# A change to a kernel

A Trainium2 kernel in Tile for eight cores. Each change is traced through the code before it is run; then its result is given, and at the end why.

## The inputs

From the reference program:

~~~python
kernel_name = 'mk_conv_preact_d2_conv_nchw512_53fb84'
~~~

The reference program's inputs, by name, type and shape, before any split over the cores:

~~~text
x: bfloat16 [8, 512, 64, 64]
L0_conv_w_q: bfloat16 [512, 512]
L0_conv_w_off1: bfloat16 [64]
L0_conv_b_off1: bfloat16 [64]
L0_conv_w_off2: bfloat16 [2, 64]
L0_conv_w_kv: bfloat16 [1024, 512]
L0_conv_w_out: bfloat16 [512, 512]
L0_conv_b_out: bfloat16 [512]
L1_conv_conv_w: bfloat16 [32, 512]
L1_conv_conv_b: bfloat16 [32]
L1_conv_dw_w: bfloat16 [32, 1, 3, 3]
L1_conv_dw_b: bfloat16 [32]
L1_conv_fc1_w: bfloat16 [256, 1024]
L1_conv_fc1_b: bfloat16 [256]
L1_conv_fc2_w: bfloat16 [1024, 256]
L1_conv_fc2_b: bfloat16 [1024]
L1_conv_de_w: bfloat16 [32, 1, 3, 3]
L1_conv_de_b: bfloat16 [32]
L1_conv_out_w: bfloat16 [512, 32]
L1_conv_out_b: bfloat16 [512]
~~~

## The kernel

This version passes the check below. Parts that the changes do not touch are left out, as marked.

~~~python
import contextlib
import numpy as np
from concourse import mybir, bass
from concourse.libnrt import (
    PhysicalAddress,
    get_dma_mask_from_physical,
    logical_to_physical_core_id,
)
BF = mybir.dt.bfloat16
F32 = mybir.dt.float32
U32 = mybir.dt.uint32
ACT = mybir.ActivationFunctionType
OP = mybir.AluOpType
AX = mybir.AxisListType
POOL = mybir.EngineType.Pool
NC_ = 8
GROUPS = [list(range(8))]
def input_shard_spec():
    return {}
class Plan:
    caps = {"xc": 5, "S": 2, "P": 4, "Z": 1, "rz": 3, "O": 2, "att": 2, "W": 1, "fo": 4}
    hop = 0.2
    comm = 4.8
    def __init__(self, nb, step):
        self.ops, self.frees = {}, {}
        for b in range(nb):
            self.sample(b, nb)
        for kind in ("Sp", "Zp", "Zl", "Op", "On", "T3p"):
            seq = [n for n in self.ops if n[0] == kind]
            for a, c in zip(seq, seq[1:]):
                self.ops[c][2].append(a)
        self.succ = {n: [] for n in self.ops}
        for n, o in self.ops.items():
            for d in o[2]:
                self.succ[d].append(n)
        level = {}
        for n in reversed(self.topo()):
            o = self.ops[n]
            level[n] = o[1] + o[4] + self.hop + max([level[c] for c in self.succ[n]], default=0.0)
        self.prio = {n: n[1] * step - level[n] for n in self.ops}
    def topo(self):
        nd = {n: len(o[2]) for n, o in self.ops.items()}
        out = [n for n, k in nd.items() if k == 0]
        for n in out:
            for c in self.succ[n]:
                nd[c] -= 1
                if nd[c] == 0:
                    out.append(c)
        return out
    def add(self, n, engine, length, deps, take=None, post=0.0, until=()):
        self.ops[n] = [engine, length, list(deps), take, post]
        if take:
            self.frees[take, n] = list(until)
    def sample(self, b, nb):
        def o(kind, *a):
            return (kind, b) + a
        add, R4 = self.add, range(4)
        add(o("X"), "SP", 0.6, [], "xc", 3.0, [o("T3e", t) for t in R4])
        for m in R4:
            for jt in range(2):
                add(o("Sp", m, jt), "PE", 0.29, [], "S", 0.0, [o("Se", m, jt)])
                take = ("P", 0.0, [o("Op", m), o("Zp", m)]) if jt == 0 else ()
                add(o("Se", m, jt), "ACT", 0.904, [o("Sp", m, jt)], *take)
            both = [o("Se", m, 0), o("Se", m, 1)]
            add(o("Zp", m), "PE", 0.55, both, "Z", 0.0, [o("Zl", m)])
            add(o("Zl", m), "ACT", 1.16, [o("Zp", m)], "rz", 0.0, [o("On", m)])
            add(o("Op", m), "PE", 0.55, both, "O", 0.0, [o("On", m)])
            take = ("att", 0.0, [o("Wp", t) for t in R4]) if m == 0 else ()
            add(o("On", m), "DVE", 0.61, [o("Op", m), o("Zl", m)], *take)
        for t in R4:
            add(o("Wp", t), "PE", 1.07, [o("On", m) for m in R4], "O", 0.0, [o("We", t)])
            add(o("We", t), "DVE", 0.67, [o("Wp", t), o("X")])
            add(o("sq", t), "DVE" if t % 2 else "ACT", 0.62, [o("We", t)])
        deps = [o(k, t) for k in ("We", "sq") for t in R4] + ([("T3s", b - 2, 0)] if b > 1 else [])
        add(o("Ws"), "Pool", 0.2, deps, None, self.comm)
        add(o("H1a"), "DVE", 0.14, [o("Ws")])
        add(o("H1p"), "PE", 0.1, [o("H1a")], "W", 0.0, [o("H2y")])
        add(o("H1e"), "DVE", 0.48, [o("H1p")])
        add(o("H1n"), "ACT", 0.34, [o("H1e")])
        add(o("H1c"), "DVE", 0.28, [o("H1n")])
        add(o("H2p"), "PE", 0.1, [o("H1c")])
        add(o("H2y"), "DVE", 0.07, [o("H2p")])
        add(o("H2q"), "PE", 0.53, [o("H1c")], "W", 0.0, [o("H2e")])
        add(o("H2e"), "DVE", 0.66, [o("H2q"), o("H2y")])
        add(o("H3p"), "PE", 0.66, [o("H2e")], "W", 0.0, [o("H3e")])
        add(o("H3e"), "DVE", 0.36, [o("H3p")])
        add(o("H4p"), "PE", 0.14, [o("H3e")], "W", 0.0, [o("H4e")])
        add(o("H4e"), "DVE", 0.17, [o("H4p")])
        add(o("H5p"), "PE", 0.5, [o("H4e")], "W", 0.0, [o("H5e")])
        add(o("H5e"), "DVE", 0.14, [o("H5p")])
        add(o("H5s"), "Pool", 0.2, [o("H5e")] + ([("T3s", 6, 0)] if b == nb - 1 else []), None, self.comm)
        add(o("T2a"), "DVE", 1.13, [o("H5s")])
        add(o("T2p"), "PE", 0.2, [o("T2a")], "W", 0.0, [o("T2e")])
        add(o("T2e"), "DVE", 0.81, [o("T2p")])
        for t in R4:
            gate = [("H1a", b + 1)] if b + 1 < nb else []
            add(o("T3p", t), "PE", 0.45, [o("T2e")] + gate, "O", 0.0, [o("T3e", t)])
            add(o("T3e", t), "DVE", 0.67, [o("T3p", t)], "fo", 0.0, [o("T3s", t)])
            add(o("T3s", t), "Pool", 0.25, [o("T3e", t)], None, 2.4)
    def order(self):
        owner, left = {}, {}
        for key, until in self.frees.items():
            left[key] = len(until)
            for n in until:
                owner.setdefault(n, []).append(key)
        nd = {n: len(o[2]) for n, o in self.ops.items()}
        ready = [n for n, k in nd.items() if k == 0]
        earliest = dict.fromkeys(self.ops, 0.0)
        engine = dict.fromkeys(("PE", "ACT", "DVE", "Pool", "SP"), 0.0)
        rings = {r: [] for r in self.caps}
        freed, last, out = {}, {}, []
        while len(out) < len(self.ops):
            best = None
            for n in ready:
                eng, _, _, take, _ = self.ops[n]
                t = max(engine[eng], earliest[n])
                if take and len(rings[take]) >= self.caps[take]:
                    t0 = freed.get((take, rings[take][-self.caps[take]]))
                    if t0 is None:
                        continue
                    t = max(t, t0)
                if best is None or (t, self.prio[n]) < best[:2]:
                    best = (t, self.prio[n], n)
            t, _, n = best
            eng, length, _, take, post = self.ops[n]
            ready.remove(n)
            out.append(n)
            if take:
                rings[take].append(n)
            engine[eng] = end = t + length
            for key in owner.get(n, ()):
                last[key] = max(last.get(key, 0.0), end + post + self.hop)
                left[key] -= 1
                if left[key] == 0:
                    freed[key] = last[key]
            for c in self.succ[n]:
                lat = post + (self.hop if self.ops[c][0] != eng else 0.0 if c[0] == n[0] else 0.13)
                earliest[c] = max(earliest[c], end + lat)
                nd[c] -= 1
                if nd[c] == 0:
                    ready.append(c)
        self.end = max(engine.values())
        return out
def kernel(tc, ins, outs):
# ... lines 145 to 150 left out
    tabs = [nc.dram_tensor(f"tab{m}", [8192, 64], BF) for m in range(4)]
# ... lines 152 to 157 left out
    for jt in range(2):
        for p in range(128):
            j = jt * 128 + p
            basep[p, jt, 0] = (j // 16) * 64.0 / 15.0 - 0.5
            basep[p, jt, 1] = (j % 16) * 64.0 / 15.0 - 0.5
    base_full = np.broadcast_to(basep[:, :, None, None, :], (128, 2, 4, 2, 2)).reshape(128, 32).copy()
    base_d = nc.inline_tensor(base_full)
    goff = np.zeros((128, 2, 4, 2), np.float32)
# ... lines 166 to 174 left out
    ):
        pa = stack.enter_context(tc.sbuf_pool(name="pa", bufs=1))
        wrk = pa
        nc.scalar.preload_act_table_set("natural_log_exp_and_others")
        def psS():
            return ps.tile([128, 1024], F32, name="S", tag="S")
        def psO():
            return ps.tile([128, 512], F32, name="O", tag="O")
        def psZ():
            return ps.tile([128, 512], F32, name="Z", tag="Z", bufs=1)
        def psW():
            return ps.tile([128, 512], F32, name="W", tag="W", bufs=1)
        ident_f = pa.tile([128, 128], F32, name="ident_f")
        nc.scalar.dma_start(out=ident_f[:], in_=ident_d[:])
        blk_f = cst.tile([128, 128], F32, name="blk_f")
        nc.scalar.dma_start(out=blk_f[:], in_=blk_d[:])
        xf = cst.tile([128, 4, 4096], BF, name="xf")
        xs = x[bass.ds(pid, 1)].rearrange("b (k p) h w -> p (b k) (h w)", p=128)
        wq_n = pa.tile([128, 4, 512], BF, name="wq_n")
        for k in range(4):
            for h in range(2):
                nc.sync.dma_start(out=xf[:, k, h * 2048 : h * 2048 + 2048], in_=xs[:, k, h * 2048 : h * 2048 + 2048])
        nc.sync.dma_start(out=wq_n[:], in_=ins["L0_conv_w_q"].rearrange("(t p) c -> p t c", p=128))
        woff1 = pa.tile([128, 1], F32, name="woff1")
        boff1 = pa.tile([128, 1], F32, name="boff1")
        w2b = pa.tile([128, 4], F32, name="w2b")
# ... lines 201 to 210 left out
        base_t = pa.tile([128, 32], F32, name="base_t")
        nc.sync.dma_start(out=base_t[:], in_=base_d[:])
        goff_t = pa.tile([128, 16], F32, name="goff_t")
        nc.sync.dma_start(out=goff_t[:], in_=goff_d[:])
        wkv_n = pa.tile([128, 8, 512], BF, name="wkv_n")
        nc.sync.dma_start(out=wkv_n[:], in_=ins["L0_conv_w_kv"].rearrange("(t p) c -> p t c", p=128))
        wo_n = pa.tile([128, 4, 512], BF, name="wo_n")
        nc.sync.dma_start(out=wo_n[:], in_=ins["L0_conv_w_out"].rearrange("(t p) c -> p t c", p=128))
        convw_n = pa.tile([32, 512], BF, name="convw_n")
        nc.sync.dma_start(out=convw_n[:], in_=ins["L1_conv_conv_w"])
        outw_n = pa.tile([128, 4, 32], BF, name="outw_n")
# ... lines 222 to 224 left out
        f1_n = pa.tile([128, 2, 160], BF, name="f1_n")
# ... lines 226 to 228 left out
        f2a_n = pa.tile([128, 256], BF, name="f2a_n")
        f2b_n = pa.tile([32, 256], BF, name="f2b_n")
        nc.sync.dma_start(out=f2a_n[:], in_=ins["L1_conv_fc2_w"][bass.ds(n0, 128), :])
        nc.sync.dma_start(out=f2b_n[:], in_=ins["L1_conv_fc2_w"][bass.ds(n1, 32), :])
        mask = cst.tile([128, 1], F32, name="mask")
        nc.sync.dma_start(out=mask[:], in_=msk_d[bass.ds(pid, 1), :].rearrange("o p -> p o"))
        f2brow = cst.tile([128, 160], BF, name="f2brow")
# ... lines 236 to 238 left out
        dwb = cst.tile([32, 1], F32, name="dwb")
        nc.gpsimd.dma_start(out=dwb[:], in_=ins["L1_conv_dw_b"].unsqueeze(1))
        dww = pa.tile([128, 9], BF, name="dww")
# ... lines 242 to 245 left out
        dew = pa.tile([128, 9], BF, name="dew")
        outb = cst.tile([128, 4], F32, name="outb")
        bout = cst.tile([128, 4], F32, name="bout")
        f1b = cst.tile([128, 2], F32, name="f1b")
        convb = cst.tile([32, 1], F32, name="convb")
        deb = cst.tile([32, 1], BF, name="deb")
# ... lines 252 to 260 left out
        ident = cst.tile([128, 128], BF, name="ident")
        nc.vector.tensor_copy(ident[:], ident_f[:])
        blk2_f = cst.tile([128, 128], F32, name="blk2_f")
        nc.vector.tensor_scalar(blk2_f[:], blk_f[:], 1.0 / 4096.0, None, op0=OP.mult)
        ones = cst.tile([128, 64], BF, name="ones")
        nc.gpsimd.memset(ones[:], 1.0)
        wkvT = pa.tile([128, 4, 1024], BF, name="wkvT")
        woT = cst.tile([128, 4, 512], BF, name="woT")
        flip = [0]
        def evac(dst, src):
            flip[0] ^= 1
            if flip[0]:
                nc.vector.tensor_copy(dst, src)
            else:
                nc.scalar.copy(dst, src)
        def transpose_weight(dst, src, t0):
            pt = ps.tile([128, 2048], BF, name="TS", tag="S")
            for k in range(4):
                for t in range(4):
                    nc.tensor.transpose(
                        pt[:, k * 512 + t * 128 : k * 512 + t * 128 + 128],
                        src[:, t0 + t, k * 128 : k * 128 + 128],
                        ident[:],
                    )
# ... lines 285 to 290 left out
        for i in range(10):
            c0 = 512 * (i % 4) + (2048 if i >= 6 else 0)
            nc.tensor.matmul(warm[:], lhsT=ident[:], rhs=xf[:, 3, c0 : c0 + 512], start=True, stop=True)
        wqp = ps.tile([128, 2048], BF, name="TS", tag="S")
        for k in range(4):
# ... lines 296 to 299 left out
        NB = 5
        st_b = pa.tile([128, 4, NB, 6], F32, name="st_b")
        mv = cst.tile([128, 4, 2], F32, name="mv")
        sa = cst.tile([128, 4], F32, name="sa")
        sq = cst.tile([128, 4], F32, name="sq")
        ND = NB * 512
        for k in range(4):
            for s in range(NB):
                nc.vector.bn_stats(st_b[:, k, s, :], xf[:, k, s * 512 : s * 512 + 512])
            junk = pa.tile([128, 4096 - ND], BF, name="junk", bufs=1)
            nc.scalar.activation(junk[:], xf[:, k, ND:], ACT.Copy, accum_out=sa[:, k : k + 1])
            junk2 = pa.tile([128, 4096 - ND], BF, name="junk2", tag="junk", bufs=1)
            nc.scalar.activation(junk2[:], xf[:, k, ND:], ACT.Square, accum_out=sq[:, k : k + 1])
            nc.vector.bn_aggr(mv[:, k, :], st_b[:, k].rearrange("p s d -> p (s d)"))
        me = cst.tile([128, 2, 4], F32, name="me")
        tmp4 = cst.tile([128, 4], F32, name="tmp4")
        f = ND / 4096.0
        nc.vector.tensor_tensor(tmp4[:], mv[:, :, 0], mv[:, :, 0], op=OP.mult)
        nc.vector.tensor_tensor(tmp4[:], tmp4[:], mv[:, :, 1], op=OP.add)
        nc.vector.tensor_scalar(sa[:], sa[:], 1.0 / 4096.0, None, op0=OP.mult)
        nc.vector.tensor_scalar(sq[:], sq[:], 1.0 / 4096.0, None, op0=OP.mult)
        nc.vector.scalar_tensor_tensor(me[:, 0, :], mv[:, :, 0], f, sa[:], op0=OP.mult, op1=OP.add)
        nc.vector.scalar_tensor_tensor(me[:, 1, :], tmp4[:], f, sq[:], op0=OP.mult, op1=OP.add)
        def group_norm(me_ap, ab, eps, wrk):
            pg = psW()
            nc.tensor.matmul(pg[:, 0:8], lhsT=blk_f[:], rhs=me_ap, start=True, stop=True)
            gs = wrk.tile([128, 2, 4], F32, name="gs")
            nc.vector.tensor_copy(gs[:].rearrange("p a b -> p (a b)"), pg[:, 0:8])
            t1 = wrk.tile([128, 4], F32, name="t1")
            nc.vector.tensor_tensor(t1[:], gs[:, 0, :], gs[:, 0, :], op=OP.mult)
            nc.vector.scalar_tensor_tensor(t1[:], gs[:, 1, :], eps, t1[:], op0=OP.add, op1=OP.subtract)
            nc.scalar.activation(t1[:], t1[:], ACT.Ln)
            nc.scalar.activation(ab[:, 0, :], t1[:], ACT.Exp, scale=-0.5)
            nc.vector.scalar_tensor_tensor(ab[:, 1, :], gs[:, 0, :], -1.0, ab[:, 0, :], op0=OP.mult, op1=OP.mult)
            return gs
        ab1 = cst.tile([128, 2, 4], F32, name="ab1")
        cwT = cst.tile([128, 4, 32], BF, name="cwT")
        cb = cst.tile([128, 4], F32, name="cb")
        owp = cst.tile([128, 4, 512], BF, name="owp")
        f1a = cst.tile([128, 256], BF, name="f1a")
        f1e = cst.tile([32, 256], BF, name="f1e")
        f2T = cst.tile([128, 2, 160], BF, name="f2T")
        tap = pa.tile([128, 4], F32, name="tap")
        nc.gpsimd.memset(tap[:], 0.0)
        ktab = {(0, 0): 1, (1, 0): 2, (1, 1): 0}
        for dy in range(2):
            for dx in range(2):
                s = dy * 2 + dx
                for py in range(2):
                    for px in range(2):
                        if (py, dy) in ktab and (px, dx) in ktab:
                            ti = ktab[(py, dy)] * 3 + ktab[(px, dx)]
                            nc.gpsimd.tensor_copy(
# ... lines 353 to 355 left out
        diag = cst.tile([128, 9, 32], BF, name="diag")
# ... lines 357 to 363 left out
        cws = [cst.tile([128, 4, 64], BF, name=f"cws{i}") for i in range(2)]
        for i in range(2):
            nc.gpsimd.memset(cws[i][:], 0.0)
        ybz = [cst.tile([128, 1], F32, name=f"ybz{i}") for i in range(2)]
        for i in range(2):
            nc.gpsimd.memset(ybz[i][:], 0.0)
        ypad = [cst.tile([128, 10, 66], BF, name=f"ypad{i}") for i in range(2)]
        ystk = [cst.tile([128, 4, 32], BF, name=f"ystk{i}") for i in range(2)]
# ... lines 372 to 374 left out
        def prep_rest():
            pt = ps.tile([128, 512], BF, name="T", tag="W", bufs=1)
# ... lines 377 to 379 left out
            ow_rep = pa.tile([128, 4, 4, 32], BF, name="ow_rep")
            nc.vector.tensor_copy(ow_rep[:], outw_n[:].unsqueeze(2).broadcast_to([128, 4, 4, 32]))
            pt = ps.tile([128, 512], BF, name="T", tag="W", bufs=1)
            for t in range(4):
                nc.tensor.transpose(pt[:, t * 128 : t * 128 + 128], ow_rep[:, t].rearrange("p s c -> p (s c)"), ident[:])
            ow4 = pa.tile([128, 512], BF, name="ow4")
# ... lines 386 to 392 left out
            for ph in range(4):
                nc.vector.tensor_scalar(owp[:, ph, :], ow4[:], tap[:, ph : ph + 1], None, op0=OP.mult)
            pt = ps.tile([128, 512], BF, name="T", tag="W", bufs=1)
            for t in range(2):
                nc.tensor.transpose(pt[:, t * 128 : t * 128 + 128], f1_n[:, t, 0:128], ident[:])
                nc.tensor.transpose(pt[0:32, 256 + t * 128 : 256 + t * 128 + 128], f1_n[:, t, 128:160], ident[:])
            nc.vector.tensor_copy(f1a[:], pt[:, 0:256])
            nc.vector.tensor_scalar(f1e[:], pt[0:32, 256:512], mask[0:32, :], None, op0=OP.mult)
            pt = ps.tile([128, 512], BF, name="T", tag="W", bufs=1)
            for t in range(2):
# ... lines 403 to 407 left out
            nc.vector.tensor_copy(f2T[:, :, 0:128], ptv[:, :, 0:128])
            nc.vector.tensor_scalar(f2T[:, :, 128:160], ptv[:, :, 128:160], mask[:], None, op0=OP.mult)
            nc.vector.tensor_scalar(f2brow[:, 128:160], f2brow[:, 128:160], mask[:], None, op0=OP.mult)
        kvT = pa.tile([128, 2, 512], BF, name="kvT")
        kvf = pa.tile([128, 4, 256], BF, name="kvf")
        qcs = [cst.tile([128, 8, 512], BF, name=f"qc{m}") for m in range(4)]
        qts, gats = {}, {}
        def q_table(m, tbs, first=False):
            if 0 in tbs:
                qts[m] = pa.tile([128, 32, 128], BF, name="qt", bufs=4)
            qt = qts[m]
            tv = tabs[m][:].rearrange("(p t g) c -> p (t g c)", p=128, g=2)
            for tb in tbs:
                pS = psS()
                for t in range(8):
                    tt = tb * 8 + t
                    for k in range(4):
                        nc.tensor.matmul(
                            pS[:, t * 128 : t * 128 + 128],
                            lhsT=xf[:, k, tt::32],
                            rhs=wqs[:, k, m * 128 : m * 128 + 128],
                            start=(k == 0),
# ... lines 430 to 448 left out
                if tb % 2 or tb > 1:
                    lo, hi = (0 if tb == 1 else tb * 1024), tb * 1024 + 1024
                    nc.sync.dma_start(out=tv[:, lo:hi], in_=qt[:].rearrange("p t c -> p (t c)")[:, lo:hi])
        def q_gather(m):
            gat = pa.tile([128, 2, 2, 2, 3, 64], BF, name="gat", bufs=4)
            for jt in range(2):
                for g in range(2):
                    for r in range(2):
                        q = ((jt * 4 + m) * 2 + g) * 2 + r
                        nc.gpsimd.indirect_dma_start(
                            gat[:, jt, g, r].rearrange("p a c -> p (a c)"),
                            None,
                            tabs[m][:],
                            bass.IndirectOffsetOnAxis(ap=idx[:, q : q + 1], axis=0),
                        )
            gats[m] = gat
        def q_sum(m, jts=(0, 1)):
            gat = gats[m]
            for jt in jts:
                q0 = (jt * 4 + m) * 2
                wv = wc[:, q0 : q0 + 2].rearrange("p g r c -> p (g r) c").unsqueeze(3).broadcast_to([128, 4, 2, 64])
                pr = pa.tile([128, 2, 4, 64], BF, name="pr", bufs=2)
# ... lines 471 to 476 left out
                h2 = pa.tile([128, 2, 2, 64], BF, name="h2", bufs=2)
# ... lines 478 to 484 left out
        def q_feats(m):
            pt = ps.tile([128, 512], BF, name="T", tag="W", bufs=1)
            for jt in range(2):
                nc.tensor.transpose(
                    pt[:, jt * 128 : jt * 128 + 128], kvT[:, jt, m * 128 : m * 128 + 128], ident[:]
                )
            nc.vector.tensor_copy(kvf[:, m, :], pt[:, 0:256])
        qss = {}
        def q_turn(m, half):
            if half == 0:
                qss[m] = pa.tile([128, 8, 512], BF, name="qs", bufs=2)
            qv = qss[m][:].rearrange("c r (p t) -> c t (r p)", t=32)
            pt = ps.tile([128, 2048], BF, name="TS", tag="S")
            for tt in range(16):
                nc.tensor.transpose(pt[:, tt * 128 : tt * 128 + 128], qts[m][:, half * 16 + tt, :], ident[:])
            cp = nc.vector.tensor_copy if m % 2 else nc.scalar.copy
            for tb in range(2 * half, 2 * half + 2):
                cp(
                    qv[:, tb * 8 : tb * 8 + 8, :],
                    pt[:, (tb % 2) * 1024 : (tb % 2) * 1024 + 1024].rearrange("c (t p) -> c t p", t=8),
                )
        def q_send(m, cc):
            cc.remote_dma_broadcast_einops(qcs[m][:], qss[m][:], remote_sem=cc.sems[m], rearrange="R P S F -> S P R F")
        kv_mine = cst.tile([128, 4, 512], BF, name="kv_mine")
        kpart = pa.tile([128, 1024], F32, name="kpart")
        pkv = {}
        def kv_part(m):
# ... lines 512 to 514 left out
            if m == 2 or m == 3:
                pk = psS()
                ks = (0, 1, 2) if m == 2 else (3,)
            for jt in range(2):
                nc.tensor.matmul(
# ... lines 520 to 541 left out
            if m == 2:
                nc.scalar.mul(kpart[:], pk[:], 0.125)
            else:
                nc.vector.scalar_tensor_tensor(
                    kv_mine[:, :, 0:256],
# ... lines 547 to 552 left out
        wqs = pa.tile([128, 4, 512], BF, name="wqs")
        nm2 = pa.tile([128, 4, 2], BF, name="nm2")
        bqr = pa.tile([128, 4], F32, name="bqr")
        brep = pa.tile([128, 512], F32, name="brep")
        bq = pa.tile([128, 4], F32, name="bq")
        nmf = pa.tile([128, 4], F32, name="nmf")
        xds = xf[:].rearrange("p k (h w) -> p k h w", w=64)
        tg = pa.tile([128, 4, 256], F32, name="tg")
        with tc.manual_schedule():
            gs1 = group_norm(me[:].rearrange("p a b -> p (a b)"), ab1, 1e-5, pa)
            for i in range(5):
                nc.tensor.matmul(warm[:], lhsT=ident[:], rhs=xf[:, 3, i * 512 : i * 512 + 512], start=True, stop=True)
            for k in range(4):
                src = wqp[:, k * 512 : k * 512 + 512]
                if k >= 2:
                    nc.scalar.activation(wqs[:, k, :], src, ACT.Copy, scale=ab1[:, 0, k : k + 1])
                else:
                    nc.vector.tensor_scalar(wqs[:, k, :], src, ab1[:, 0, k : k + 1], None, op0=OP.mult)
            nc.vector.tensor_scalar(nmf[:], gs1[:, 0, :], -1.0, None, op0=OP.mult)
            nc.vector.tensor_copy(nm2[:, :, 0], nmf[:])
            nc.vector.tensor_tensor(nm2[:, :, 1], nmf[:], nm2[:, :, 0], op=OP.subtract)
# ... lines 574 to 597 left out
            nc.vector.tensor_reduce(
                out=bqr[:], in_=pbq[:, 0:8].rearrange("p (m t) -> p m t", t=2), op=OP.add, axis=AX.X
            )
            nc.vector.tensor_scalar(bq[:], bqr[:], woff1[:], boff1[:], op0=OP.mult, op1=OP.add)
# ... lines 602 to 609 left out
        seen = pa.tile([1, 4, 8], BF, name="seen")
        with (
            tc.collective(replica_groups=GROUPS, shared_outs=[t[:] for t in qcs], sems=4) as cc,
            tc.manual_schedule(),
        ):
            q_table(0, [0], first=True)
            po = psW()
            for jt in range(2):
                for m in range(4):
                    c0 = (jt * 4 + m) * 4
                    nc.tensor.matmul(
                        po[:, c0 : c0 + 4], lhsT=tg[:, m, jt * 128 : jt * 128 + 128], rhs=w2b[:], start=True, stop=True
                    )
            off = pa.tile([128, 32], F32, name="off")
            th = nc.scalar.activation(off[:], po[:, 0:32], ACT.Tanh)
            pl = nc.scalar.preload_act_table_set("natural_log_exp_and_others")
            tc.add_manual_dep(
# ... lines 627 to 631 left out
            pp = pa.tile([128, 32], F32, name="pp")
            nc.vector.scalar_tensor_tensor(pp[:], off[:], 4.0 * 64.0 / 15.0, base_t[:], op0=OP.mult, op1=OP.add)
            fl = pa.tile([128, 32], F32, name="fl")
            nc.vector.tensor_scalar(fl[:], pp[:], -0.5, 0.0, op0=OP.add, op1=OP.max)
            nc.vector.tensor_scalar(fl[:], fl[:], 62.0, 8388608.0, op0=OP.min, op1=OP.add)
            nc.vector.tensor_scalar(fl[:], fl[:], -8388608.0, None, op0=OP.add)
            flv = fl[:].rearrange("p (q d) -> p q d", d=2)
            idf = pa.tile([128, 16, 2], F32, name="idf")
            nc.vector.scalar_tensor_tensor(idf[:, :, 0], flv[:, :, 0], 64.0, flv[:, :, 1], op0=OP.mult, op1=OP.add)
            nc.vector.scalar_tensor_tensor(idf[:, :, 0], idf[:, :, 0], 2.0, goff_t[:], op0=OP.mult, op1=OP.add)
            nc.vector.tensor_scalar(idf[:, :, 1], idf[:, :, 0], 128.0, None, op0=OP.add)
            idx = pa.tile([128, 32], U32, name="idx")
            nc.vector.tensor_copy(idx[:], idf[:].rearrange("p a b -> p (a b)"))
            q_table(0, [1, 2, 3])
            q_gather(0)
            wt = pa.tile([128, 2, 32], F32, name="wt")
            nc.vector.tensor_tensor(wt[:, 0, :], fl[:], pp[:], op=OP.subtract)
            nc.vector.tensor_scalar(wt[:, 1, :], wt[:, 0, :], 1.0, None, op0=OP.add)
            wneg = pa.tile([128, 2, 32], F32, name="wneg")
            nc.vector.tensor_scalar(wneg[:], wt[:], -1.0, None, op0=OP.mult)
            nc.vector.tensor_tensor(wt[:], wt[:], wneg[:], op=OP.max)
            nc.vector.tensor_scalar(wt[:], wt[:], -1.0, 1.0, op0=OP.mult, op1=OP.add)
            nc.vector.tensor_scalar(wt[:], wt[:], 0.0, None, op0=OP.max)
            wtv = wt[:].rearrange("p n (q d) -> p n q d", d=2)
            wc = pa.tile([128, 16, 2, 2], BF, name="wc")
# ... lines 657 to 671 left out
            for m in (0, 2):
                for half in range(2):
                    q_turn(m, half)
                    q_turn(m + 1, half)
                q_send(m, cc)
                q_send(m + 1, cc)
                if m == 0:
                    q_sum(2)
# ... lines 680 to 688 left out
            for m in range(4):
                cc.wait_inc(cc.sems[m], 16, acquire=[qcs[m][:]])
        xkv = xf[:].rearrange("p m (b n) -> p m b n", n=512)
        with (
            tc.collective(replica_groups=GROUPS, shared_outs=[xf[:]], sems=4) as cc,
            tc.manual_schedule(),
        ):
            for m in range(4):
                if m > 1:
                    nc.gpsimd.tensor_copy(seen[:, m, :], xkv[0:1, m - 2, :, 0])
                cc.remote_dma_broadcast_einops(
                    xkv[:, m], kv_mine[:, m, :], remote_sem=cc.sems[m], repeat="R p f -> S p R f"
                )
                cc.wait_inc(cc.sems[m], 16, acquire=[xkv[:, m]])
            transpose_weight(woT, wo_n, 0)
            prep_rest()
        stack.close()
        wrk = stack.enter_context(tc.sbuf_pool(name="pb", bufs=2, reuse_waits="tile"))
        NST = 7
        stg = [wrk.tile([128, 7, 512], BF, name=f"stg{i}", bufs=1) for i in range(NST)]
        yas = [wrk.tile([128, 8, 64], F32, name=f"ya{i}", bufs=1) for i in range(2)]
        salls = [wrk.tile([128, 8, 8], F32, name=f"sall{i}", bufs=1) for i in range(8)]
        T = {}
        odma, copied = [], {}
        NB = Plan.caps
        def after(later, earlier, why):
            tc.add_manual_dep(
                later.ins,
                earlier.ins.name,
                mybir.DependencyInfo(mybir.DependencyClass.Sync, mybir.DependencyReason.DATA),
                reason=why,
            )
        def X(b):
            T["x", b] = xc = wrk.tile([128, 4, 512], BF, name="xc", bufs=NB["xc"])
            nc.sync.dma_start(
                out=xc[:], in_=x[b].rearrange("(k p) h w -> p k (h w)", p=128)[:, :, bass.ds(pid * 512, 512)]
            )
        def Sp(b, m, jt):
            T["S", b, m, jt] = pS = psS()
            for h in range(2):
                nc.tensor.matmul(
                    pS[:, h * 512 : h * 512 + 512],
                    lhsT=xkv[64 * h : 64 * h + 64, m, b, jt * 128 : jt * 128 + 128],
                    rhs=qcs[m][64 * h : 64 * h + 64, b, :],
                    start=True,
                    stop=True,
                )
        def Se(b, m, jt):
            if jt == 0:
                T["P", b, m] = wrk.tile([128, 2, 2, 512], BF, name="P", bufs=NB["P"])
            P, pS = T["P", b, m], T.pop(("S", b, m, jt))
            nc.scalar.activation(P[:, jt].rearrange("p a b -> p (a b)"), pS[:], ACT.Exp)
        def Zp(b, m):
            T["Z", b, m] = pZ = psZ()
            P = T["P", b, m]
            for jt in range(2):
                for h in range(2):
                    nc.tensor.matmul(
                        pZ[64 * h : 64 * h + 64, :],
                        lhsT=ones[:],
                        rhs=P[:, jt, h, :],
                        start=(jt == 0),
                        stop=(jt == 1),
                    )
        def Zl(b, m):
            pZ = T.pop(("Z", b, m))
            lz = wrk.tile([128, 512], F32, name="lz", bufs=1)
            nc.scalar.activation(lz[:], pZ[:], ACT.Ln)
            T["rz", b, m] = rz = wrk.tile([128, 512], F32, name="rz", bufs=NB["rz"])
            nc.scalar.activation(rz[:], lz[:], ACT.Exp, scale=-1.0)
        def Op(b, m):
            T["O", b, m] = pO = psO()
            P = T["P", b, m]
            for jt in range(2):
                for h in range(2):
                    v0 = 256 + jt * 128 + h * 64
                    nc.tensor.matmul(
                        pO[64 * h : 64 * h + 64, :],
                        lhsT=xkv[:, m, b, v0 : v0 + 64],
                        rhs=P[:, jt, h, :],
                        start=(jt == 0),
                        stop=(jt == 1),
                    )
        def On(b, m):
            if m == 0:
                T["att", b] = wrk.tile([128, 4, 512], BF, name="att", bufs=NB["att"])
            pO, rz = T.pop(("O", b, m)), T.pop(("rz", b, m))
            nc.vector.tensor_tensor(T["att", b][:, m, :], pO[:], rz[:], op=OP.mult)
        def Wp(b, ot):
            T["w", b, ot] = pw = psO()
            for m in range(4):
                nc.tensor.matmul(
                    pw[:],
                    lhsT=woT[:, m, ot * 128 : ot * 128 + 128],
                    rhs=T["att", b][:, m, :],
                    start=(m == 0),
                    stop=(m == 3),
                )
        def We(b, ot):
            if ("st", b) not in T:
                T["st", b] = wrk.tile([128, 2, 4], F32, name="st")
# ... lines 790 to 795 left out
                op0=OP.add,
                op1=OP.add,
                accum_out=T["st", b][:, 0, ot : ot + 1],
            )
        def sq(b, ot):
            x2, acc = T["x", b][:, ot, :], T["st", b][:, 1, ot : ot + 1]
            jk = wrk.tile([128, 512], BF, name=f"jk{ot % 2}", bufs=1)
            if ot % 2 == 0:
                nc.scalar.activation(jk[:], x2, ACT.Square, accum_out=acc)
            else:
                nc.vector.scalar_tensor_tensor(jk[:], x2, 1.0, x2, op0=OP.mult, op1=OP.mult, accum_out=acc)
        def Ws(b):
            sall = salls[b]
            cc.remote_dma_broadcast_einops(
                sall[:], T["st", b][:].rearrange("p a b -> p (a b)"), remote_sem=cc.sems[b], repeat="R p f -> S p R f"
            )
            for d in copied.get((b - 2, 0), ()):
                after(cc.last_trigger, d, "slots free")
            cc.wait_inc(cc.sems[b], 16, acquire=[sall[:]])
        def H1a(b):
            T["me", b] = me2 = wrk.tile([128, 8], F32, name="me2")
            nc.vector.tensor_reduce(out=me2[:], in_=salls[b][:].rearrange("p r f -> p f r"), op=OP.add, axis=AX.X)
        def H1p(b):
            T["pg", b] = pg = psW()
            nc.tensor.matmul(pg[:, 0:8], lhsT=blk2_f[:], rhs=T["me", b][:], start=True, stop=True)
        def H1e(b):
            pg = T["pg", b]
            T["gs", b] = gs = wrk.tile([128, 2, 4], F32, name="gs")
            nc.vector.tensor_copy(gs[:].rearrange("p a b -> p (a b)"), pg[:, 0:8])
            T["t1", b] = t1 = wrk.tile([128, 4], F32, name="t1")
            nc.vector.tensor_tensor(t1[:], gs[:, 0, :], gs[:, 0, :], op=OP.mult)
            nc.vector.scalar_tensor_tensor(t1[:], gs[:, 1, :], 1e-5, t1[:], op0=OP.add, op1=OP.subtract)
        def H1n(b):
            t1 = T["t1", b]
            T["rstd", b] = rstd = wrk.tile([128, 4], F32, name="rstd")
            nc.scalar.activation(t1[:], t1[:], ACT.Ln)
            nc.scalar.activation(rstd[:], t1[:], ACT.Exp, scale=-0.5)
        def H1c(b):
            rstd, gs, cw = T["rstd", b], T["gs", b], cws[b % 2]
            T["nm", b] = nm = wrk.tile([128, 4], BF, name="nm")
            nc.vector.scalar_tensor_tensor(nm[:], gs[:, 0, :], -1.0, rstd[:], op0=OP.mult, op1=OP.mult)
            nc.vector.tensor_tensor(cw[:, :, 0:32], cwT[:], rstd[:].unsqueeze(2).broadcast_to([128, 4, 32]), op=OP.mult)
        def H2p(b):
            pg, nm = T["pg", b], T["nm", b]
            for k in range(4):
                nc.tensor.matmul(
                    pg[0:32, 8:9], lhsT=cwT[:, k, :], rhs=nm[:, k : k + 1], start=(k == 0), stop=(k == 3)
                )
        def H2y(b):
            nc.vector.tensor_tensor(ybz[b % 2][0:32, :], T.pop(("pg", b))[0:32, 8:9], convb[:], op=OP.add)
        def H2q(b):
            T["py", b] = py = psW()
            for k in range(4):
                c0 = 64 * (k % 2)
                nc.tensor.matmul(
                    py[c0 : c0 + 64, :],
                    lhsT=cws[b % 2][:, k, :],
                    rhs=T["x", b][:, k, :],
                    start=(k < 2),
                    stop=(k >= 2),
                )
        def H2e(b):
            py = T.pop(("py", b))
            nc.vector.tensor_scalar(
                ypad[b % 2][:, 1:9, 1:65], py[:].rearrange("p (h w) -> p h w", w=64), ybz[b % 2][:], None, op0=OP.add
            )
        def H3p(b):
# ... lines 863 to 866 left out
            for i, (ky, kx) in enumerate(taps):
                nr = 5 if ky == 0 else 4
                nc.tensor.matmul(
                    pdv[:, 0:nr, :],
# ... lines 871 to 875 left out
        def H3e(b):
            pd = T.pop(("pd", b))
            T["ydc", b] = ydc = wrk.tile([32, 160], BF, name="ydc")
            nc.vector.tensor_scalar(ydc[:, 0:128], pd[0:32, 0:128], dwb[:], None, op0=OP.add)
            nc.vector.tensor_copy(ydc[:, 128:160], pd[0:32, 128:160])
        def H4p(b):
            ydc = T["ydc", b]
            T["pt", b] = pt = ps.tile([128, 512], BF, name="T", tag="W", bufs=1)
            nc.tensor.transpose(pt[:, 0:32], ydc[:, 0:128], ident[0:32, 0:32])
            nc.tensor.transpose(pt[0:32, 32:64], ydc[:, 128:160], ident[0:32, 0:32])
        def H4e(b):
            pt = T.pop(("pt", b))
            T["yd", b] = yd = wrk.tile([128, 2, 32], BF, name="yd")
            nc.vector.tensor_copy(yd[:, 0, :], pt[:, 0:32])
            nc.vector.tensor_copy(yd[0:32, 1, :], pt[0:32, 32:64])
        def H5p(b):
            yd = T["yd", b]
            T["p1", b] = p1 = psW()
            for t in range(2):
                c0 = t * 128
                nc.tensor.matmul(
                    p1[:, t * 32 : t * 32 + 32], lhsT=f1a[:, c0 : c0 + 128], rhs=yd[:, 0, :], start=True, stop=False
                )
                nc.tensor.matmul(
                    p1[:, t * 32 : t * 32 + 32], lhsT=f1e[:, c0 : c0 + 128], rhs=yd[0:32, 1, :], start=False, stop=True
                )
        def H5e(b):
            T["y1", b] = y1 = wrk.tile([128, 64], F32, name="y1")
            nc.vector.tensor_copy(y1[:], T.pop(("p1", b))[:, 0:64])
        def H5s(b):
            ya = yas[b % 2]
            cc.remote_dma_broadcast_einops(ya[:], T["y1", b][:], remote_sem=cc.sems[8 + b], repeat="R p f -> S p R f")
            if b == 7:
                for d in copied[6, 0]:
                    after(cc.last_trigger, d, "slots free")
            cc.wait_inc(cc.sems[8 + b], 16, acquire=[ya[:]])
        def T2a(b):
            ysum = wrk.tile([128, 64], F32, name="ysum")
            nc.vector.tensor_reduce(out=ysum[:], in_=yas[b % 2][:].rearrange("p r f -> p f r"), op=OP.add, axis=AX.X)
            T["yr", b] = yr = wrk.tile([128, 2, 4, 32], BF, name="yr")
            for t in range(2):
                nc.vector.tensor_scalar(
                    yr[:, t],
                    ysum[:, t * 32 : t * 32 + 32].unsqueeze(1).broadcast_to([128, 4, 32]),
                    f1b[:, t : t + 1],
                    None,
                    op0=OP.add,
                )
        def T2p(b):
            yr = T["yr", b]
            T["p2", b] = p2 = psW()
            for t in range(2):
                nc.tensor.matmul(
                    p2[:, 0:160],
                    lhsT=yr[:, t].rearrange("p s c -> p (s c)"),
                    rhs=f2T[:, t, :],
                    start=(t == 0),
                    stop=(t == 1),
                )
        def T2e(b):
            yk = ystk[b % 2]
            p2v = T.pop(("p2", b))[:, 0:160].rearrange("p (h w) -> p h w", w=32)
            fbv = f2brow[:].rearrange("p (h w) -> p h w", w=32)
            for s in range(4):
                dy, dx = s // 2, s % 2
                sl = slice(32 * s, 32 * s + 32)
                nc.vector.tensor_tensor(
                    yk[sl, :, 0 : 32 - dx], p2v[sl, dy : dy + 4, dx:32], fbv[sl, dy : dy + 4, dx:32], op=OP.add
                )
        def T3p(b, ot):
            T["pf", b, ot] = pf = psO()
            pfv = pf[:].rearrange("p (a u b v) -> p u v a b", a=4, u=2, b=32, v=2)
            for ph in range(4):
                nc.tensor.matmul(
                    pfv[:, ph // 2, ph % 2],
                    lhsT=owp[:, ph, ot * 128 : ot * 128 + 128],
                    rhs=ystk[b % 2][:],
                    start=True,
                    stop=True,
                )
        def T3e(b, ot):
            T["fo", b, ot] = fo = wrk.tile([128, 512], BF, name="fo", bufs=NB["fo"])
            nc.vector.scalar_tensor_tensor(
                fo[:], T.pop(("pf", b, ot))[:], cb[:, ot : ot + 1], T["x", b][:, ot, :], op0=OP.add, op1=OP.add
            )
        def T3s(b, ot):
            fo = T.pop(("fo", b, ot))
            piece = 4 * b + ot
            sg = stg[piece % NST]
            sem = cc.sems[16 + piece]
            for arm in tc.SwitchCoreId([POOL], n=256):
                me_, n4 = arm.logical % 8, arm.node_id_4
                first = arm.logical - me_
                phys = [
                    PhysicalAddress.from_phys(logical_to_physical_core_id((first + r) % 128, n4, trn_type="TRN2"))
                    for r in range(8)
                ]
                masks = [get_dma_mask_from_physical(p.phys % 128, phys[0].phys % 128) for p in phys]
                if me_ == 0:
                    cc.wait_inc(sem, sum(bin(v).count("1") for v in masks[1:]), acquire=[sg[:]])
                else:
                    cc.remote_dma(
                        sg[:, me_ - 1],
                        fo[:],
                        remote_sem=sem,
                        pid=phys[0].pnc,
                        routing_id=arm.pa.rid,
                        dma_engine_mask=masks[me_],
                    )
            ov = oc_view[b, ot * 128 : ot * 128 + 128, :]
            for c0, c1 in ((0, 1), (1, 4), (4, 8)):
                src = sg[:, c0 - 1 : c1 - 1].rearrange("p r n -> p (r n)") if c0 else fo[:]
                d = nc.sync.dma_start(out=ov[:, c0 * 512 : c1 * 512], in_=src, cond=(pid == 0))
                if len(odma) >= 3:
                    after(d, odma[-3], "few output copies in flight")
                odma.append(d)
            copied[b, ot] = odma[-2:]
        work = dict(
            X=X, Sp=Sp, Se=Se, Zp=Zp, Zl=Zl, Op=Op, On=On, Wp=Wp, We=We, sq=sq, Ws=Ws, H1a=H1a, H1p=H1p, H1e=H1e,
            H1n=H1n, H1c=H1c, H2p=H2p, H2y=H2y, H2q=H2q, H2e=H2e, H3p=H3p, H3e=H3e, H4p=H4p, H4e=H4e, H5p=H5p,
            H5e=H5e, H5s=H5s, T2a=T2a, T2p=T2p, T2e=T2e, T3p=T3p, T3e=T3e, T3s=T3s,
        )
        bufs = [t[:] for t in salls + yas + stg]
        with (
            tc.collective(replica_groups=GROUPS, shared_outs=bufs, sems=48) as cc,
            tc.manual_schedule(),
        ):
            for kind, *at in Plan(8, 16.0).order():
                work[kind](*at)
~~~

## The check

Each version is built for the chip and then run in the instruction-level simulator with its race detector on. The run must end, and the outputs must be finite and agree with the reference within bounds. A version can fail by a data race, a semaphore race, a deadlock, NaN or inf, wrong values, a read of memory that it has not written, or a refusal by the build. The simulator fills memory that was never written with NaN and refuses most reads of bytes that still belong to an earlier tile. Tile gives a tile its slot at its first write; tiles of one tag take their slots in the order in which the code first writes them, while other ready work may be reordered; a deadlock over slots is found when the kernel is built.

## Change 1, to the kernel above

~~~diff
--- before.py
+++ after.py
@@ -20,7 +20,8 @@
 class Plan:
     caps = {"xc": 5, "S": 2, "P": 4, "Z": 1, "rz": 3, "O": 2, "att": 2, "W": 1, "fo": 4}
     hop = 0.2
-    comm = 4.8
+    comm = 6.5
+    turn = {"Sp": 1, "Zp": 2, "Op": 2, "H2q": 3}
     def __init__(self, nb, step):
         self.ops, self.frees = {}, {}
         for b in range(nb):
@@ -58,20 +59,20 @@
         add(o("X"), "SP", 0.6, [], "xc", 3.0, [o("T3e", t) for t in R4])
         for m in R4:
             for jt in range(2):
-                add(o("Sp", m, jt), "PE", 0.29, [], "S", 0.0, [o("Se", m, jt)])
+                add(o("Sp", m, jt), "PE", 0.27, [], "S", 0.0, [o("Se", m, jt)])
                 take = ("P", 0.0, [o("Op", m), o("Zp", m)]) if jt == 0 else ()
                 add(o("Se", m, jt), "ACT", 0.904, [o("Sp", m, jt)], *take)
             both = [o("Se", m, 0), o("Se", m, 1)]
-            add(o("Zp", m), "PE", 0.55, both, "Z", 0.0, [o("Zl", m)])
+            add(o("Zp", m), "PE", 0.53, both, "Z", 0.0, [o("Zl", m)])
             add(o("Zl", m), "ACT", 1.16, [o("Zp", m)], "rz", 0.0, [o("On", m)])
-            add(o("Op", m), "PE", 0.55, both, "O", 0.0, [o("On", m)])
+            add(o("Op", m), "PE", 0.53, both, "O", 0.0, [o("On", m)])
             take = ("att", 0.0, [o("Wp", t) for t in R4]) if m == 0 else ()
             add(o("On", m), "DVE", 0.61, [o("Op", m), o("Zl", m)], *take)
         for t in R4:
-            add(o("Wp", t), "PE", 1.07, [o("On", m) for m in R4], "O", 0.0, [o("We", t)])
+            add(o("Wp", t), "PE", 1.05, [o("On", m) for m in R4], "O", 0.0, [o("We", t)])
             add(o("We", t), "DVE", 0.67, [o("Wp", t), o("X")])
             add(o("sq", t), "DVE" if t % 2 else "ACT", 0.62, [o("We", t)])
-        deps = [o(k, t) for k in ("We", "sq") for t in R4] + ([("T3s", b - 2, 0)] if b > 1 else [])
+        deps = [o(k, t) for k in ("We", "sq") for t in R4] + ([("T3s", b - 2, 0)] if 1 < b < 7 else [])
         add(o("Ws"), "Pool", 0.2, deps, None, self.comm)
         add(o("H1a"), "DVE", 0.14, [o("Ws")])
         add(o("H1p"), "PE", 0.1, [o("H1a")], "W", 0.0, [o("H2y")])
@@ -88,12 +89,12 @@
         add(o("H4e"), "DVE", 0.17, [o("H4p")])
         add(o("H5p"), "PE", 0.5, [o("H4e")], "W", 0.0, [o("H5e")])
         add(o("H5e"), "DVE", 0.14, [o("H5p")])
-        add(o("H5s"), "Pool", 0.2, [o("H5e")] + ([("T3s", 6, 0)] if b == nb - 1 else []), None, self.comm)
+        add(o("H5s"), "Pool", 0.2, [o("H5e")], None, self.comm)
         add(o("T2a"), "DVE", 1.13, [o("H5s")])
         add(o("T2p"), "PE", 0.2, [o("T2a")], "W", 0.0, [o("T2e")])
         add(o("T2e"), "DVE", 0.81, [o("T2p")])
         for t in R4:
-            gate = [("H1a", b + 1)] if b + 1 < nb else []
+            gate = [("H1a", b + 1)] if b < 6 else []
             add(o("T3p", t), "PE", 0.45, [o("T2e")] + gate, "O", 0.0, [o("T3e", t)])
             add(o("T3e", t), "DVE", 0.67, [o("T3p", t)], "fo", 0.0, [o("T3s", t)])
             add(o("T3s", t), "Pool", 0.25, [o("T3e", t)], None, 2.4)
@@ -108,12 +109,14 @@
         earliest = dict.fromkeys(self.ops, 0.0)
         engine = dict.fromkeys(("PE", "ACT", "DVE", "Pool", "SP"), 0.0)
         rings = {r: [] for r in self.caps}
-        freed, last, out = {}, {}, []
+        freed, last, out, tiling = {}, {}, [], 0
         while len(out) < len(self.ops):
             best = None
             for n in ready:
                 eng, _, _, take, _ = self.ops[n]
                 t = max(engine[eng], earliest[n])
+                if eng == "PE" and self.turn.get(n[0], 0) != tiling:
+                    t += 0.1
                 if take and len(rings[take]) >= self.caps[take]:
                     t0 = freed.get((take, rings[take][-self.caps[take]]))
                     if t0 is None:
@@ -123,6 +126,8 @@
                     best = (t, self.prio[n], n)
             t, _, n = best
             eng, length, _, take, post = self.ops[n]
+            if eng == "PE":
+                tiling = self.turn.get(n[0], 0)
             ready.remove(n)
             out.append(n)
             if take:
@@ -706,8 +711,9 @@
         wrk = stack.enter_context(tc.sbuf_pool(name="pb", bufs=2, reuse_waits="tile"))
         NST = 7
         stg = [wrk.tile([128, 7, 512], BF, name=f"stg{i}", bufs=1) for i in range(NST)]
-        yas = [wrk.tile([128, 8, 64], F32, name=f"ya{i}", bufs=1) for i in range(2)]
+        yas = [wrk.tile([128, 8, 64], F32, name=f"ya{i}", bufs=1) for i in range(4)]
         salls = [wrk.tile([128, 8, 8], F32, name=f"sall{i}", bufs=1) for i in range(8)]
+        late = [xkv[:, m, 0:7, :] for m in range(4)] + [q[:, 0:7, :] for q in qcs]
         T = {}
         odma, copied = [], {}
         NB = Plan.caps
@@ -809,7 +815,7 @@
             cc.remote_dma_broadcast_einops(
                 sall[:], T["st", b][:].rearrange("p a b -> p (a b)"), remote_sem=cc.sems[b], repeat="R p f -> S p R f"
             )
-            for d in copied.get((b - 2, 0), ()):
+            for d in copied.get((b - 2, 0), ()) if b < 7 else ():
                 after(cc.last_trigger, d, "slots free")
             cc.wait_inc(cc.sems[b], 16, acquire=[sall[:]])
         def H1a(b):
@@ -903,15 +909,12 @@
             T["y1", b] = y1 = wrk.tile([128, 64], F32, name="y1")
             nc.vector.tensor_copy(y1[:], T.pop(("p1", b))[:, 0:64])
         def H5s(b):
-            ya = yas[b % 2]
+            ya = yas[b % 4]
             cc.remote_dma_broadcast_einops(ya[:], T["y1", b][:], remote_sem=cc.sems[8 + b], repeat="R p f -> S p R f")
-            if b == 7:
-                for d in copied[6, 0]:
-                    after(cc.last_trigger, d, "slots free")
             cc.wait_inc(cc.sems[8 + b], 16, acquire=[ya[:]])
         def T2a(b):
             ysum = wrk.tile([128, 64], F32, name="ysum")
-            nc.vector.tensor_reduce(out=ysum[:], in_=yas[b % 2][:].rearrange("p r f -> p f r"), op=OP.add, axis=AX.X)
+            nc.vector.tensor_reduce(out=ysum[:], in_=yas[b % 4][:].rearrange("p r f -> p f r"), op=OP.add, axis=AX.X)
             T["yr", b] = yr = wrk.tile([128, 2, 4, 32], BF, name="yr")
             for t in range(2):
                 nc.vector.tensor_scalar(
@@ -961,7 +964,7 @@
         def T3s(b, ot):
             fo = T.pop(("fo", b, ot))
             piece = 4 * b + ot
-            sg = stg[piece % NST]
+            sg = stg[piece % NST][:] if b < 6 else late[piece - 24]
             sem = cc.sems[16 + piece]
             for arm in tc.SwitchCoreId([POOL], n=256):
                 me_, n4 = arm.logical % 8, arm.node_id_4
@@ -972,10 +975,10 @@
                 ]
                 masks = [get_dma_mask_from_physical(p.phys % 128, phys[0].phys % 128) for p in phys]
                 if me_ == 0:
-                    cc.wait_inc(sem, sum(bin(v).count("1") for v in masks[1:]), acquire=[sg[:]])
+                    cc.wait_inc(sem, sum(bin(v).count("1") for v in masks[1:]), acquire=[sg])
                 else:
                     cc.remote_dma(
-                        sg[:, me_ - 1],
+                        sg[:, me_ - 1, :],
                         fo[:],
                         remote_sem=sem,
                         pid=phys[0].pnc,
@@ -984,7 +987,7 @@
                     )
             ov = oc_view[b, ot * 128 : ot * 128 + 128, :]
             for c0, c1 in ((0, 1), (1, 4), (4, 8)):
-                src = sg[:, c0 - 1 : c1 - 1].rearrange("p r n -> p (r n)") if c0 else fo[:]
+                src = sg[:, c0 - 1 : c1 - 1, :].rearrange("p r n -> p (r n)") if c0 else fo[:]
                 d = nc.sync.dma_start(out=ov[:, c0 * 512 : c1 * 512], in_=src, cond=(pid == 0))
                 if len(odma) >= 3:
                     after(d, odma[-3], "few output copies in flight")
@@ -995,7 +998,7 @@
             H1n=H1n, H1c=H1c, H2p=H2p, H2y=H2y, H2q=H2q, H2e=H2e, H3p=H3p, H3e=H3e, H4p=H4p, H4e=H4e, H5p=H5p,
             H5e=H5e, H5s=H5s, T2a=T2a, T2p=T2p, T2e=T2e, T3p=T3p, T3e=T3e, T3s=T3s,
         )
-        bufs = [t[:] for t in salls + yas + stg]
+        bufs = [t[:] for t in salls + yas + stg + qcs] + [xf[:]]
         with (
             tc.collective(replica_groups=GROUPS, shared_outs=bufs, sems=48) as cc,
             tc.manual_schedule(),
~~~

### Trace

1. The diff, hunk by hunk.
 - `comm = 6.5`, `turn`: planner constants only.
 - PE lengths 0.27/0.53/1.05: planner estimates. `if 1 < b < 7`: sample 7's `Ws` loses its planned edge from `T3s(5,0)`.
 - `H5s` loses the edge from `T3s(6,0)` at b=7.
 - `gate ... if b < 6`: `T3p(6,*)` no longer follows `H1a(7)`.
 - `order()`: a 0.1 penalty when the PE tiling kind changes.
 - `yas`: 2 to 4 tiles of [128,8,64] F32. `late`: eight views, `xkv[:, m, 0:7, :]` and `q[:, 0:7, :]`.
 - `Ws`: no manual dependency on `copied[5,0]` at b=7.
 - `H5s`/`T2a`: `yas[b % 4]`, and the b=7 wait on `copied[6,0]` is gone.
 - `T3s`: pieces 24..31 land in `late[piece - 24]`; `sg` becomes an access pattern.
 - `bufs`: adds `qcs` and `xf[:]` to the collective's shared outputs.

2. Planner arithmetic. `turn` is a class attribute read as `self.turn.get(n[0], 0)`; `tiling` starts at 0 in the same tuple assignment as `freed, last, out`. The penalty changes only `t`; readiness and ring tests are unchanged. An op is emitted only after all its `deps` and, for ring tags, after the ops that free the slot (`if t0 is None: continue`). Every core emits the same list. Only edges are removed, so no new cycle enters the graph.

3. Shapes of the late views. `xkv` is `xf` [128,4,4096] seen as [128,4,8,512]; `xkv[:, m, 0:7, :]` is [128,7,512]. `qcs[m]` is [128,8,512], so `q[:, 0:7, :]` is [128,7,512]. Both match a `stg` tile. Piece 24 gives index 0, piece 27 index 3 (xkv, m=3), piece 28 index 4 (qcs 0), piece 31 index 7. `sg[:, me_ - 1, :]` with `me_` 1..7 uses rows 0..6. `sg[:, 0:3, :]` and `sg[:, 3:7, :]` merge to contiguous 1536 and 2048 elements. `xf`, `qcs` come from `cst`, which `stack.close()` does not visibly end: `pa` is the pool named as entered on that stack, and the unchanged `Sp` reads both afterwards.

4. Does a late piece overwrite attention operands still needed? Readers are `Sp(b)` (`xkv[..., m, b, 0:256]`, `qcs[m][..., b, :]`) and `Op(b)` (`xkv[:, m, b, 256..511]`). The late views cover b=0..6. Row 7, which sample 7 reads, lies outside them, so `Sp(7)` and `Op(7)` may run while late pieces land.

5. For rows 0..6, what orders core 0's reads before another core's remote write? Take core 3 and piece 24. Its `remote_dma` reads `fo`, written by `T3e(6,0)`, after `T3p(6,0)`, `T2e(6)`, `T2p(6)`, `T2a(6)`. `T2a(6)` reads `yas[2]` after `cc.wait_inc(cc.sems[14], 16, acquire=[ya[:]])`, the full count and so including core 0's own broadcast. Core 0 sends that `y1(6)` only after H1 to H5 of sample 6, thus after its `Ws(6)` send, whose `st` comes from `We(6,*)`, `Wp(6,*)`, `On(6,*)`, `Op(6,*)` and `Sp(6,*)`. Samples 0..5 precede on the PE: the planner chains `"Sp"` and `"Op"` in sample order, and the Trainium skill's TensorE page states that matmuls start and complete in program order. Every read of rows 0..6 on core 0 therefore happens before the send. Piece 28 adds the same chain for sample 7. The removed `H1a(7)` gate is not a link in it.

6. Are the gates removed from the `stg` slots still needed? Piece p reuses slot p-7. Pieces 20..23 (b=5) reuse 13..16. `T3p(5)` is gated by `H1a(6)`, which needs core 0's `Ws(6)`, which carries `after(..., copied[4,0])`; piece 16 is exactly (4,0). Earlier copies are covered by the `odma[-3]` chain together with the pair kept in `copied`. A middle case: pieces 12..15 reuse 5..8, `T3p(3)` waits on `H1a(4)`, `Ws(4)` on `copied[2,0]`, piece 8. Pieces 24..31 use no `stg` slot and no `late` view twice. The dropped waits at `Ws(7)` and `H5s(7)` protected pieces 24..31 in the old slots only.

7. Those waits also ordered `ya` reuse. With modulo 2, `H5s(7)` would overwrite the tile `T2a(5)` reads with less ordering. With modulo 4, b=7 uses `yas[3]`, last read by `T2a(3)`. For a non-zero receiver, `Ws(5)` follows `T3s(3,0)` on Pool, whose `remote_dma` needs `fo` from `T3e(3,0)` and thus `T2a(3)`. On core 0 the Pool arm waits for senders and does not read `fo`. There `Ws(5)` waits for `copied[3,0]`, two SP copies issued behind the `fo` copy on the same queue; that copy waits for `T3e(3,0)` before issue, so `T2a(3)` is finished. A sender's `H5s(7)` comes after receiving `Ws(7)` from everyone, later than `Ws(5)`. Trips b=4, 5, 6 reuse the tiles of 0, 1, 2 under `Ws(2)`, `Ws(3)`, `Ws(4)`.

8. Could the freer tail reorder the persistent pairs or two-slot tags? `ystk[1]` is written by `T2e(5)` and `T2e(7)`; `T3p(5,*)` must come between. It needs `H1a(6)`, while `T2e(7)` needs two exchanges after `Ws(7)`, about 13 µs of `comm` alone, and `Ws(7)` needs all of sample 7's attention. `cws`, `ypad` and `st` likewise stay two samples apart. The exact order list cannot be run by hand; no edge that separates them is visibly short.

9. Pool blocking: core 0 stops at `wait_inc(sem)` in `T3s(6,0)`; may `H5s(7)` lie behind it? Its senders need only `H5s(6)`, already earlier in the same Pool order on all cores. No cycle. Semaphores 0..7, 8..15, 16..47 are each used for one event and fit `sems=48`.

10. Space. `yas` grows 4096 B. Printed `cst` tiles, rounded to 32 B: big ones 77824, others 8960, together 86784. `pb`: `stg` 50176, `yas` 8192, `salls` 2048, `xc` 20480, `P` 16384, `rz` 6144, `lz` 2048, `att` 8192, `fo` 4096, `jk` 2048, small double-buffered tags 3328: 123136. Sum 209920 against about 212,800 usable, about 2,900 spare. Lines 166-174, 201-210 and 252-260 are left out, so any further lasting tile there is unknown; the printed ones fit.

11. Shared outputs: `qcs` and `xf` now belong to the open collective while `Sp` reads them without a new acquire. Their contents were acquired in the two earlier collectives (`acquire=[qcs[m][:]]`, `acquire=[xkv[:, m]]`). The Trainium skill does not say how listing a filled buffer is treated; no printed line clears it. `acquire=[sg]` on core 0 orders the SP copies after arrival.

12. Weighing. No fault follows from printed lines. The riskiest new access is the remote write into `xkv` rows 0..6, closed by the `wait_inc(cc.sems[8 + b], 16, ...)` of sample 6 before `T2a(6)`, and by `0:7` sparing row 7. Residual risks are the tight space and the collective's treatment of live shared buffers. The forecast is a pass.

Verdict before the run: it passes the check (chance of passing: 79 in 100).

### Result

The version passed the check.

## Why change 1 passed

A near version failed with a data race:

~~~text
concourse.bass_interp.WorkerRaceCondition: Worker process crashed during simulation: 1 (exit code 1), 2 (exit code 1), 3 (exit code 1), 4 (exit code 1), 5 (exit code 1), 6 (exit code 1), 7 (exit code 1), 8 (exit code 1)
Worker 1 raised bass_rust.RaceCondition: Multi-core race on ya1_1494: prior op issued by core 0, current op issued by core 2 (detected on core 0)
WRITE(ya1_1494) without proper synchronization with prior op READ(ya1_1494) which is core 0 DVE instruction #357, but this WRITE is only synchronized with core 0 DVE instructions through #343.
[cut]
~~~

From that version to this one:

~~~diff
--- before.py
+++ after.py
@@ -712,5 +712,5 @@
         NST = 7
         stg = [wrk.tile([128, 7, 512], BF, name=f"stg{i}", bufs=1) for i in range(NST)]
-        yas = [wrk.tile([128, 8, 64], F32, name=f"ya{i}", bufs=1) for i in range(2)]
+        yas = [wrk.tile([128, 8, 64], F32, name=f"ya{i}", bufs=1) for i in range(4)]
         salls = [wrk.tile([128, 8, 8], F32, name=f"sall{i}", bufs=1) for i in range(8)]
         late = [xkv[:, m, 0:7, :] for m in range(4)] + [q[:, 0:7, :] for q in qcs]
@@ -910,10 +910,10 @@
             nc.vector.tensor_copy(y1[:], T.pop(("p1", b))[:, 0:64])
         def H5s(b):
-            ya = yas[b % 2]
+            ya = yas[b % 4]
             cc.remote_dma_broadcast_einops(ya[:], T["y1", b][:], remote_sem=cc.sems[8 + b], repeat="R p f -> S p R f")
             cc.wait_inc(cc.sems[8 + b], 16, acquire=[ya[:]])
         def T2a(b):
             ysum = wrk.tile([128, 64], F32, name="ysum")
-            nc.vector.tensor_reduce(out=ysum[:], in_=yas[b % 2][:].rearrange("p r f -> p f r"), op=OP.add, axis=AX.X)
+            nc.vector.tensor_reduce(out=ysum[:], in_=yas[b % 4][:].rearrange("p r f -> p f r"), op=OP.add, axis=AX.X)
             T["yr", b] = yr = wrk.tile([128, 2, 4, 32], BF, name="yr")
             for t in range(2):
~~~

A peer writes `ya` remotely, so its order after this core's `T2a` must travel through messages. With `yas[b % 2]`, sample 7 writes the tile that `T2a(5)` read. In the kernel before the change, `Ws(7)` waited for `copied[5, 0]` and `H5s(7)` for `copied[6, 0]`; the output copies of those pieces come after `T3e`, hence after `T2a(5)`. The change removes both waits.

The near version keeps two tiles. Its message says that core 2's write to `ya1` is unsynchronized with a read by core 0 DVE instruction #357, known only through #343. The pair is not named; the code leaves only `H5s(7)` against `T2a(5)`, because `Ws(3)` and `Ws(5)` keep their waits for `copied[1, 0]` and `copied[3, 0]`. Instruction #343 likely belongs to what core 0's `Ws(7)` send had waited for.

With `yas[b % 4]`, `H5s(7)` writes `yas[3]`, last read by `T2a(3)`. `Ws(5)` still waits for `copied[3, 0]`, because `if b < 7` drops only sample 7. Every sender needs `Ws(7)` from core 0 before its own `H5s(7)`, and that comes after `Ws(5)`. Samples 4, 5 and 6 reuse tiles 0, 1 and 2 behind `Ws(2)`, `Ws(3)` and `Ws(4)`.

The rule, from the message and the code: a remote overwrite must follow the local read through a chain of signals, not time.

On a chip. No chip run of this version is shown, and a pass in the simulator leaves that open.

The trace in hindsight. Step 7 decided it: it saw that modulo 2 leaves `T2a(5)` weakly ordered and that `Ws(5)` covers `T2a(3)`.

Step 6's "in the old slots only" is false: the dropped waits also ordered the reuse of `ya`, as step 7 says. Its "`T3p(3)` waits on `H1a(4)`" is false as a wait at run time: the gate is a planner edge that fixes only the order of the code, and the order it needs comes from `T3e(3, *)` standing behind `H1a(4)` on the in-order DVE queue. Step 7's "the Pool arm waits for senders" and step 9's "core 0 stops at `wait_inc(sem)`" are false: `wait_inc` only declares the count and holds no engine; later users of the acquired buffer wait.

The recounted sums hold: 86784 + 123136 = 209920 bytes, about 2,900 spare. Step 10 left unseen tiles open and step 11 the listing of live buffers; the pass settles both for the build and simulator.

To carry over. When a change removes a wait before a remote send, list every buffer that peers overwrite which that wait ordered, and for each find the last local read and a remaining signal chain from it to the sender; here four `ya` tiles moved the reuse behind an earlier wait that stayed.
